# A change to a kernel

A Trainium2 kernel in Tile for eight cores. Each change is traced through the code before it is run; then its result is given, and at the end why.

## The inputs

From the reference program:

~~~python
kernel_name = 'mk_adj_preln_d2_adj_r2_d45499'
_drawn_inputs = setup_float32
def setup_float32(seed: int=0):
    np.random.seed(seed)
    _w = jnp.asarray
    def _rec_inputs():
        import jax
        import jax.numpy as jnp
        _gk = jax.random.key(0)
        x = -8.776e-05 + 1 * jax.random.normal(jax.random.fold_in(_gk, 1), (10000, 128), jnp.float32)
        _a = jax.random.bernoulli(jax.random.fold_in(_gk, 2), 0.0016, (10000, 10000))
        _a = jnp.logical_or(_a, jnp.eye(10000, dtype=bool))
        _af = _a.astype(jnp.float32)
        _af = _af * jax.random.uniform(jax.random.fold_in(_gk, 3), (10000, 10000), jnp.float32, 0.05, 1)
        adj = _af
        return (x, adj)
    x, adj = _rec_inputs()
    def _L0_gnn_setup():
        import jax, jax.numpy as jnp
        import numpy as np
        N_USER = 10000
        N_ITEM = 10000
        HID = 128
        key = jax.random.key(0)
        k1, k2, k3, k4, k5, k6, k7 = jax.random.split(key, 7)
        scale = 1.0 / np.sqrt(HID)
        return {'user_feat': jax.random.normal(k1, (N_USER, HID), dtype=jnp.float32), 'item_feat': jax.random.normal(k2, (N_ITEM, HID), dtype=jnp.float32), 'adj': jax.random.uniform(k3, (N_USER, N_ITEM), dtype=jnp.float32), 'W_item': jax.random.uniform(k4, (HID, HID), dtype=jnp.float32, minval=-scale, maxval=scale), 'b_item': jax.random.uniform(k5, (HID,), dtype=jnp.float32, minval=-scale, maxval=scale), 'W_user': jax.random.uniform(k6, (HID, HID), dtype=jnp.float32, minval=-scale, maxval=scale), 'b_user': jax.random.uniform(k7, (HID,), dtype=jnp.float32, minval=-scale, maxval=scale)}
    _L0_gnn_all = _L0_gnn_setup()
    _L0_gnn_in = {k: v for k, v in _L0_gnn_all.items() if k in ('item_feat', 'W_item', 'b_item', 'W_user', 'b_user')}
    del _L0_gnn_all
    def _L1_gnn_setup():
        import jax, jax.numpy as jnp
        import numpy as np
        key = jax.random.key(0)
        k1, k2, k3, k4 = jax.random.split(key, 4)
        N, F_in, F_out = (4096, 128, 128)
        x = jax.random.normal(k1, (N, F_in), dtype=jnp.float32)
        adj = jax.random.uniform(k2, (N, N), dtype=jnp.float32)
        lim = 1.0 / np.sqrt(F_in)
        W = jax.random.uniform(k3, (F_out, F_in), dtype=jnp.float32, minval=-lim, maxval=lim)
        b = jax.random.uniform(k4, (F_out,), dtype=jnp.float32, minval=-lim, maxval=lim)
        return {'x': x, 'adj': adj, 'W': W, 'b': b}
    _L1_gnn_all = _L1_gnn_setup()
    _L1_gnn_in = {k: v for k, v in _L1_gnn_all.items() if k in ('W', 'b')}
    del _L1_gnn_all
    return {'x': x, 'adj': adj, 'L0_gnn_item_feat': _L0_gnn_in['item_feat'], 'L0_gnn_W_item': _L0_gnn_in['W_item'], 'L0_gnn_b_item': _L0_gnn_in['b_item'], 'L0_gnn_W_user': _L0_gnn_in['W_user'], 'L0_gnn_b_user': _L0_gnn_in['b_user'], 'L1_gnn_W': _L1_gnn_in['W'], 'L1_gnn_b': _L1_gnn_in['b']}
def setup_float32(seed=0):
    import zlib
    import numpy as np
    out = dict(_drawn_inputs(seed))
    spreads = {}
    factors = {}
    for name, (base, spread) in spreads.items():
        noise = np.random.default_rng([zlib.crc32(name.encode()), seed]).standard_normal(out[name].shape)
        drawn = base * np.exp(spread * noise) if base else spread * noise
        out[name] = jnp.asarray(drawn.astype(out[name].dtype))
    for name, factor in factors.items():
        out[name] = (out[name] * factor).astype(out[name].dtype)
    return out
def setup_inputs():
    return {k: jnp.asarray(v).astype(jnp.bfloat16) for k, v in setup_float32(0).items()}
~~~

## The kernel

This version passes the check below.

~~~python
import contextlib
from concourse import mybir
from concourse.masks import make_identity
BF16 = mybir.dt.bfloat16
F32 = mybir.dt.float32
U32 = mybir.dt.uint32
ACT = mybir.ActivationFunctionType
ALU = mybir.AluOpType
F = 128
RP = 1250
G = 10
NROW = [128] * 9 + [98]
NK = [8] * 9 + [7]
EPS = 1e-5
GROUPS = [list(range(8))]
BANKS = [[0, 1, 2, 3], [4, 5, 6, 7], [8, 9]]
ORDER = [0, 4, 8, 1, 5, 2, 6, 3, 7, 9]
CHUNKS = [(0, 1), (2, 3), (4,), (5, 6), (7, 8), (9,)]
N_BIG = 23
EARLY = [2, 14, 15, 16, 16, 17, 18, 18, 18, 0]
AHEAD = [0, 4, 4, 4, 4, 0, 0, 0, 0, 0]
HOLD = [0] * 7 + [6, 15, 0]
BEFORE = 17
LAG = [2, 2, 2, 2, 2, 1, 1, 1, 1, 1]
N_SMALL = 14
def input_shard_spec():
    rows = ("core_a", "core_b", "hbm")
    return {"x": (rows, None), "adj": (rows, None)}
def kernel(tc, ins, outs):
    nc = tc.nc
    x, adj, item = ins["x"], ins["adj"], ins["L0_gnn_item_feat"]
    ov = outs[0].rearrange("(r n) f -> r n f", r=8)
    mine = [nc.dram_tensor(f"mine{g}", [16, NK[g] * F], BF16) for g in range(G)]
    mo = [nc.dram_tensor(f"mo{g}", [n, F], BF16) for g, n in enumerate(NROW)]
    with (
        tc.sbuf_pool(name="const", bufs=1) as cp,
        tc.sbuf_pool(name="adjb", bufs=N_BIG) as apb,
        tc.sbuf_pool(name="adjs", bufs=N_SMALL) as aps,
        tc.sbuf_pool(name="stage", bufs=3) as sp,
        tc.sbuf_pool(name="work", bufs=2) as wp,
        tc.psum_pool(name="acc0", bufs=2) as pa0,
        tc.psum_pool(name="acc1", bufs=1) as pa1,
        tc.psum_pool(name="psm", bufs=1) as psm,
    ):
        sup = cp.tile([128, 79, F], BF16, name="sup")
        itm = cp.tile([128, 79, F + 2], BF16, name="itm")
        with contextlib.ExitStack() as es:
            es.enter_context(tc.manual_schedule())
            def load(g, h):
                t = sp.tile([128, 2, 2500], BF16, name="stg")
                base = 128 * g + 64 * h
                n = min(64, RP - base)
                if n == 64:
                    av = adj[base:base + 64, :].rearrange("(b r) (q c) -> q r b c", b=2, q=4)
                    for b in (((0,), (1,)) if (g, h) == (0, 0) else ((0, 1),)):
                        for q in range(4):
                            nc.sync.dma_start(out=t[32 * q:32 * q + 32, b[0]:b[-1] + 1, :],
                                              in_=av[q][:, b[0]:b[-1] + 1, :])
                else:
                    nc.gpsimd.memset(t[:, 1, :].bitcast(U32), 0)
                    av = adj[base:base + 32, :].rearrange("r (q c) -> q r c", q=4)
                    aw = adj[base + 32:base + n, :].rearrange("r (q c) -> q r c", q=4)
                    for q in range(4):
                        nc.sync.dma_start(out=t[32 * q:32 * q + n - 32, 1, :], in_=aw[q])
                    for q in range(4):
                        nc.sync.dma_start(out=t[32 * q:32 * q + 32, 0, :], in_=av[q])
                return t
            def new_tiles():
                return [(apb if len(c) > 1 else aps).tile([128, 4 * len(c), 128], U32,
                                                          name="adjB" if len(c) > 1 else "adjS") for c in CHUNKS]
            def flip(t, tiles, j, h, b, n):
                m = 64 * h + 32 * b
                c = CHUNKS[j]
                off = 64 * c[0]
                u = t[:, b:b + n, :].bitcast(U32).rearrange("p b (s u) -> p b s u", s=2)
                if j in (2, 5):
                    w = 4 if j == 2 else 3
                    nc.vector.transpose(
                        tiles[j][:, 0:w, m:m + 32 * n].rearrange("p t (b m) -> p b t m", b=n),
                        u[:, :, :, off:off + 16 * w].rearrange("p b s (c t) -> p b t s c", t=w))
                    if j == 5:
                        nc.vector.transpose(
                            tiles[5][:, 3, :].bitcast(BF16)[:, m:m + 32 * n].rearrange("p (b m) -> p b m", b=n),
                            t[:, b:b + n, :].rearrange("p b (s v) -> p b s v", s=2)[:, :, :, 1234:1250])
                else:
                    for i in range(n):
                        nc.vector.transpose(
                            tiles[j][:, :, m + 32 * i:m + 32 * i + 32],
                            u[:, i, :, off:off + 128].rearrange("p s (g c t) -> p g t s c", g=2, c=16, t=4))
            def lhs(tiles, k):
                if k == 78:
                    return tiles[5][:, 3, :].bitcast(BF16)[:, 0:128]
                c, i = k // 8, k % 8
                j = next(j for j, cc_ in enumerate(CHUNKS) if c in cc_)
                b = 4 * (c - CHUNKS[j][0]) + i // 2
                return tiles[j][:, b, :].bitcast(BF16).rearrange("p (m e) -> p m e", e=2)[:, :, i % 2]
            def slots(cols):
                return [k for c in cols for k in range(8 * c, 8 * c + NK[c])]
            adjT = {}
            st0 = [load(0, 0), load(0, 1)]
            iv = item.rearrange("(r o) f -> r o f", r=8)
            def load_item(g, eng):
                k = 8 if g < 9 else 6
                eng.dma_start(
                    out=sup[:, 8 * g:8 * g + k, :],
                    in_=iv[:, 128 * g:128 * g + 16 * k, :].rearrange("r (c k) f -> r c (k f)", k=k))
            xt = cp.tile([128, G, F], BF16, name="xt")
            nc.vector.memset(xt[:, 9, :], 0.0)
            nc.scalar.dma_start(out=xt[:, 0:9, :], in_=x[0:1152, :].rearrange("(g p) f -> p g f", p=128))
            nc.scalar.dma_start(out=xt[0:98, 9, :], in_=x[1152:1250, :])
            ident = cp.tile([128, 128], BF16, name="ident")
            make_identity(nc, ident[:])
            ones = cp.tile([128, 128], BF16, name="ones")
            nc.gpsimd.memset(ones[:], 1.0 / 128)
            epst = cp.tile([128, 1], F32, name="epst")
            nc.gpsimd.memset(epst[:], EPS)
            wld, bias = {}, {}
            def load_w(wn):
                wld[wn] = cp.tile([128, 128], BF16, name=f"ld{wn}")
                nc.gpsimd.dma_start(out=wld[wn][:], in_=ins[wn][:, :])
            def load_b(bn):
                t = cp.tile([128, F], BF16, name=f"B{bn}")
                nc.gpsimd.dma_start(out=t[:], in_=ins[bn].rearrange("(o f) -> o f", o=1)[:, :].to_broadcast([128, F]))
                bias[bn] = t
            for wn in ("L0_gnn_W_user", "L0_gnn_W_item", "L1_gnn_W"):
                load_w(wn)
            load_b("L0_gnn_b_user")
            for g in range(4):
                load_item(g, nc.gpsimd)
            for g in range(4, G):
                load_item(g, nc.sync)
            nc.sync.dma_start(out=sup[:, 78, :], in_=iv[:, 1234:1250, :])
            for bn in ("L0_gnn_b_item", "L1_gnn_b"):
                load_b(bn)
            zero = cp.tile([128, 512], BF16, name="zero")
            nc.gpsimd.memset(zero[:], 0.0)
            nc.gpsimd.dma_start(out=mine[9][:, :], in_=zero[0:112, 0:128])
            def transposed(src, dst):
                pt = psm.tile([128, 128], BF16, name="ptr")
                nc.tensor.transpose(pt[:], src, ident[:])
                nc.scalar.copy(dst, pt[:])
            wT = {}
            for wn in wld:
                wT[wn] = cp.tile([128, 128], BF16, name=f"T{wn}")
                transposed(wld[wn][:], wT[wn][:])
            acc1 = [pa1.tile([128, len(b), F], F32, name=f"accb{i}") for i, b in enumerate(BANKS)]
            slot = {g: (acc1[i], j) for i, b in enumerate(BANKS) for j, g in enumerate(b)}
            for i, b in enumerate(BANKS):
                nc.tensor.matmul(acc1[i][:].rearrange("p j f -> p (j f)"), zero[:, 0:128], zero[:, 0:128 * len(b)],
                                 start=True, stop=True, skip_group_check=True)
            nc.vector.memset(itm[:, 0:78, F:F + 2], 1.0)
            tiles = new_tiles()
            adjT[0] = tiles
            def copy_item(g):
                k = 8 if g < 9 else 6
                nc.vector.tensor_copy(itm[:, 8 * g:8 * g + k, 0:F], sup[:, 8 * g:8 * g + k, :])
            mv0 = cp.tile([128, G, 2], F32, name="mv0")
            rs0 = cp.tile([128, G], F32, name="rs0")
            nm0 = cp.tile([128, G], F32, name="nm0")
            def stats(lo, hi):
                for g in range(lo, hi):
                    st = wp.tile([128, 6], F32, name="bst")
                    nc.vector.bn_stats(st[:], xt[:, g, :])
                    nc.vector.bn_aggr(mv0[:, g, :], st[:])
            stats(0, G)
            nc.scalar.activation(rs0[:], mv0[:, :, 1], ACT.Sqrt, bias=epst[:])
            def flips(bs, js):
                for b in bs:
                    for j in js:
                        flip(st0[b // 2], tiles, j, b // 2, b % 2, 1)
            flips((0,), range(6))
            nc.vector.reciprocal(rs0[:], rs0[:])
            nc.vector.scalar_tensor_tensor(nm0[:], mv0[:, :, 0], -1.0, rs0[:], ALU.mult, ALU.mult)
            flips((1,), range(6))
            copy_item(0)
            copy_item(1)
            flips((2, 3), range(6))
            for g in range(2, 8):
                copy_item(g)
            copy_item(8)
            copy_item(9)
            valid = cp.tile([128, 1], F32, name="valid")
            nc.vector.tensor_reduce(valid[:], ident[:].rearrange("p (a b) -> p a b", b=16)[:, :, 14:16],
                                    mybir.AxisListType.XY, ALU.add)
            nc.vector.tensor_scalar(itm[:, 78, 0:F], sup[:, 78, :], valid[:], None, ALU.mult)
            nc.vector.tensor_copy(itm[:, 78, F:F + 1], valid[:])
            def layer0_mm(g, acc, cols):
                for k in slots(cols):
                    nc.tensor.matmul(acc[:], lhs(adjT[g], k), itm[:, k, 0:F + 1], start=(k == 0), stop=(k == 78))
            done = set()
            def layer1(r, c):
                bank, j = slot[r]
                done.add((r, c))
                for k in slots([c]):
                    nc.tensor.matmul(bank[:, j, :], lhs(adjT[r], k), sup[:, k, :],
                                     start=False, stop=(k == 78), skip_group_check=True)
            xs = cp.tile([128, G, F], F32, name="xs")
            dis = cp.tile([128, G], F32, name="dis")
            def warm(n):
                for _ in range(n):
                    nc.tensor.matmul(acc1[1][:].rearrange("p j f -> p (j f)"), zero[:, 0:128], zero[:, :],
                                     start=False, stop=False, skip_group_check=True)
            user = cp.tile([128, G, F], BF16, name="user")
            def user_act(lo, hi):
                for g in range(lo, hi):
                    nc.scalar.activation(user[:, g, :], xt[:, g, :], ACT.Relu, bias=nm0[:, g:g + 1], scale=rs0[:, g:g + 1])
            def user_mm(lo, hi):
                n = hi - lo
                pt = psm.tile([128, 4, 128], BF16, name="ptr")
                for i in range(n):
                    nc.tensor.transpose(pt[:, i, :], user[:, lo + i, :], ident[:])
                t = wp.tile([128, 4, 128], BF16, name="hTu", bufs=1)
                nc.scalar.copy(t[:, 0:n, :], pt[:, 0:n, :])
                warm(4)
                pu = psm.tile([128, 4, F], F32, name="ps")
                for i in range(n):
                    nc.tensor.matmul(pu[:, i, :], ones[:], bias["L0_gnn_b_user"][:], start=True, stop=False)
                    nc.tensor.matmul(pu[:, i, :], t[:, i, :], wT["L0_gnn_W_user"][:], start=False, stop=True)
                nc.scalar.copy(user[:, lo:hi, :], pu[:, 0:n, :])
            user_act(0, G)
            warm(6)
            for lo in (0, 4, 8):
                user_mm(lo, min(lo + 4, G))
            def self_loop(g, sd):
                bank, j = slot[g]
                nc.tensor.matmul(bank[:, j, :], ident[:], sd[:], start=False, stop=False, skip_group_check=True)
            pend = []
            def take(seq, n):
                for _ in range(min(n, len(seq))):
                    f, a = seq.pop(0)
                    f(*a)
            exchange = contextlib.ExitStack()
            cc = exchange.enter_context(tc.collective(replica_groups=GROUPS, shared_outs=[sup[:]], sems=G))
            last = None
            for g in range(G):
                fl = []
                if g == 0:
                    acc = pa0.tile([128, F + 1], F32, name="acc")
                    layer0_mm(0, acc, range(G))
                else:
                    acc = nxt
                    layer0_mm(g, acc, range(AHEAD[g - 1], G))
                if g + 1 < G:
                    nxt = pa0.tile([128, F + 1], F32, name="acc")
                if g + 1 < G:
                    s0, s1 = last or (load(g + 1, 0), load(g + 1, 1))
                    adjT[g + 1] = nt = new_tiles()
                    fl = [(flip, (s0, nt, j, 0, b, 1)) for j in (0, 1, 3, 4) for b in (0, 1)]
                    fl += [(flip, (s0, nt, j, 0, 0, 2)) for j in (2, 5)]
                    fl += [(flip, (s1, nt, j, 1, b, 1)) for j in (0, 1) for b in (0, 1)]
                    fl += [(flip, (s1, nt, 2, 1, 0, 2))]
                    fl += [(flip, (s1, nt, j, 1, b, 1)) for j in (3, 4) for b in (0, 1)]
                    fl += [(flip, (s1, nt, 5, 1, 0, 2))]
                todo = [(layer1, (r, c)) for c in range(G) for r in range(G)
                        if (r, c) not in done and max(r, c + LAG[g]) <= g]
                if g == 9:
                    todo = sorted(todo, key=lambda p: ORDER.index(p[1][0]))[0:BEFORE]
                ag = wp.tile([128, F], BF16, name="ag")
                nc.scalar.copy(ag[:], acc[:, 0:F])
                rsum = wp.tile([128, 1], F32, name="rsum")
                nc.scalar.copy(rsum[:], acc[:, F:F + 1])
                dg = wp.tile([128, 128], BF16, name="dg")
                nc.scalar.activation(dg[:], ident[:], ACT.Copy, scale=rsum[:])
                if g == 7:
                    last = (load(9, 0), load(9, 1))
                take(pend, 1)
                take(todo, 1)
                agT = wp.tile([128, 128], BF16, name="agT")
                transposed(ag[:], agT[:])
                take(todo, 1)
                py = psm.tile([128, F], F32, name="py")
                nc.tensor.matmul(py[:], ident[:], user[:, g, :], start=True, stop=False)
                nc.tensor.matmul(py[:], dg[:], bias["L0_gnn_b_item"][:], start=False, stop=False)
                nc.tensor.matmul(py[:], agT[:], wT["L0_gnn_W_item"][:], start=False, stop=True)
                take(todo, 1)
                take(fl, EARLY[g])
                x1 = xs[:, g, :]
                nc.vector.scalar_tensor_tensor(x1, py[:], 0.0, xt[:, g, :], ALU.max, ALU.add)
                isz = wp.tile([128, 1], F32, name="isz")
                nc.vector.tensor_scalar(isz[:], rsum[:], -1.0, None, ALU.is_equal)
                st = wp.tile([128, 6], F32, name="bst")
                nc.vector.bn_stats(st[:], x1)
                sq = wp.tile([128, 2], F32, name="sq")
                nc.vector.scalar_tensor_tensor(sq[:, 0:1], rsum[:], 1.0, isz[:], ALU.add, ALU.add)
                mv = wp.tile([128, 2], F32, name="bmv")
                nc.vector.bn_aggr(mv[:], st[:])
                nc.vector.tensor_scalar(sq[:, 1:2], mv[:, 1:2], EPS, None, ALU.add)
                rt = wp.tile([128, 2], F32, name="rt")
                nc.scalar.activation(rt[:], sq[:], ACT.Sqrt)
                take(fl, 1)
                ri = wp.tile([128, 2], F32, name="ri")
                nc.vector.reciprocal(ri[:], rt[:])
                nm = wp.tile([128, 1], F32, name="nm")
                nc.vector.scalar_tensor_tensor(nm[:], mv[:, 0:1], -1.0, ri[:, 1:2], ALU.mult, ALU.mult)
                nc.vector.scalar_tensor_tensor(dis[:, g:g + 1], isz[:], 0.0, ri[:, 0:1], ALU.is_equal, ALU.mult)
                hr = wp.tile([128, F], BF16, name="hr")
                nc.scalar.activation(hr[:], x1, ACT.Relu, bias=nm[:], scale=ri[:, 1:2])
                take(todo, min(5, len(todo) - 1))
                if g == 0:
                    warm(9)
                layer0_mm(g + 1, nxt, range(AHEAD[g]))
                hT = wp.tile([128, 128], BF16, name="hT")
                transposed(hr[:], hT[:])
                if todo:
                    take(todo, 1)
                ps = psm.tile([128, F], F32, name="ps")
                nc.tensor.matmul(ps[:], ones[:], bias["L1_gnn_b"][:], start=True, stop=False)
                nc.tensor.matmul(ps[:], hT[:], wT["L1_gnn_W"][:], start=False, stop=True)
                if g == 0:
                    warm(10)
                sd = wp.tile([128, F], BF16, name="sd")
                nc.scalar.activation(sd[:], ps[:], ACT.Copy, scale=dis[:, g:g + 1])
                pend = [(self_loop, (g, sd))]
                if g < 9:
                    nc.gpsimd.dma_start(out=mine[g][:, :].rearrange("c (k f) -> (c k) f", k=8), in_=sd[:])
                else:
                    nc.gpsimd.dma_start(out=mine[g][:, 0:6 * F].rearrange("c (k f) -> c k f", k=6), in_=sd[0:96, :])
                    nc.gpsimd.dma_start(out=mine[g][14:16, 6 * F:7 * F], in_=sd[96:98, :])
                dst = sup[:, 8 * g:8 * g + NK[g], :].rearrange("p k f -> p (k f)")
                inc = cc.remote_dma_broadcast_einops(dst, mine[g][:, :], remote_sem=cc.sems[g],
                                                     repeat="R c f -> S (R c) f")
                cc.wait_inc(cc.sems[g], inc, acquire=[dst])
                take(fl, 99)
                take(todo, len(todo) - HOLD[g])
            take(pend, 1)
            exchange.close()
            co = es.enter_context(tc.collective(replica_groups=GROUPS, shared_outs=[itm[:]], sems=G, stream="out"))
            for r in ORDER:
                for c in range(G):
                    if (r, c) not in done:
                        layer1(r, c)
                bank, j = slot[r]
                n = NROW[r]
                fo = xt[:, r, :]
                nc.vector.scalar_tensor_tensor(fo, bank[:, j, :], dis[:, r:r + 1], xs[:, r, :], ALU.mult, ALU.add)
                nc.scalar.dma_start(out=mo[r][:, :], in_=xt[0:n, r, :])
                e = 8 if n == 128 else 7
                box = itm[:, :, :].rearrange("p k f -> p (k f)")[0:8 * n // e, 1024 * r:1024 * r + e * F]
                inc = co.remote_dma_broadcast_einops(
                    box, mo[r][:, :].rearrange("(c e) f -> c (e f)", e=e),
                    remote_sem=co.sems[r], repeat="R c f -> S (R c) f")
                co.wait_inc(co.sems[r], inc, acquire=[box])
                nc.sync.dma_start(
                    out=ov[:, 128 * r:128 * r + n, :].rearrange("r (c e) f -> r c (e f)", e=e), in_=box)
~~~

## The check

Each version is built for the chip and then run in the instruction-level simulator with its race detector on. The run must end, and the outputs must be finite and agree with the reference within bounds. A version can fail by a data race, a semaphore race, a deadlock, NaN or inf, wrong values, a read of memory that it has not written, or a refusal by the build. The simulator fills memory that was never written with NaN and refuses most reads of bytes that still belong to an earlier tile. Tile gives a tile its slot at its first write; tiles of one tag take their slots in the order in which the code first writes them, while other ready work may be reordered; a deadlock over slots is found when the kernel is built.

## Change 1, to the kernel above

~~~diff
--- before.py
+++ after.py
@@ -17,9 +17,11 @@
 ORDER = [0, 4, 8, 1, 5, 2, 6, 3, 7, 9]
 CHUNKS = [(0, 1), (2, 3), (4,), (5, 6), (7, 8), (9,)]
 N_BIG = 23
-EARLY = [2, 14, 15, 16, 16, 17, 18, 18, 18, 0]
-AHEAD = [0, 4, 4, 4, 4, 0, 0, 0, 0, 0]
-HOLD = [0] * 7 + [6, 15, 0]
+EARLY = [2, 14, 15, 16, 16, 17, 18, 18, 99, 0]
+AHEAD = [0, 4, 4, 4, 4, 4, 0, 0, 10, 0]
+FILL = [1] * 10
+MID = [5] * 8 + [0, 5]
+HOLD = [0] * 7 + [6, 99, 0]
 BEFORE = 17
 LAG = [2, 2, 2, 2, 2, 1, 1, 1, 1, 1]
 N_SMALL = 14
@@ -254,7 +256,7 @@
                 todo = [(layer1, (r, c)) for c in range(G) for r in range(G)
                         if (r, c) not in done and max(r, c + LAG[g]) <= g]
                 if g == 9:
-                    todo = sorted(todo, key=lambda p: ORDER.index(p[1][0]))[0:BEFORE]
+                    todo = sorted(todo, key=lambda p: (p[1][1] == 8, ORDER.index(p[1][0])))[0:BEFORE]
                 ag = wp.tile([128, F], BF16, name="ag")
                 nc.scalar.copy(ag[:], acc[:, 0:F])
                 rsum = wp.tile([128, 1], F32, name="rsum")
@@ -264,15 +266,15 @@
                 if g == 7:
                     last = (load(9, 0), load(9, 1))
                 take(pend, 1)
-                take(todo, 1)
+                take(todo, FILL[g])
                 agT = wp.tile([128, 128], BF16, name="agT")
                 transposed(ag[:], agT[:])
-                take(todo, 1)
+                take(todo, FILL[g])
                 py = psm.tile([128, F], F32, name="py")
                 nc.tensor.matmul(py[:], ident[:], user[:, g, :], start=True, stop=False)
                 nc.tensor.matmul(py[:], dg[:], bias["L0_gnn_b_item"][:], start=False, stop=False)
                 nc.tensor.matmul(py[:], agT[:], wT["L0_gnn_W_item"][:], start=False, stop=True)
-                take(todo, 1)
+                take(todo, FILL[g])
                 take(fl, EARLY[g])
                 x1 = xs[:, g, :]
                 nc.vector.scalar_tensor_tensor(x1, py[:], 0.0, xt[:, g, :], ALU.max, ALU.add)
@@ -295,14 +297,14 @@
                 nc.vector.scalar_tensor_tensor(dis[:, g:g + 1], isz[:], 0.0, ri[:, 0:1], ALU.is_equal, ALU.mult)
                 hr = wp.tile([128, F], BF16, name="hr")
                 nc.scalar.activation(hr[:], x1, ACT.Relu, bias=nm[:], scale=ri[:, 1:2])
-                take(todo, min(5, len(todo) - 1))
+                take(todo, min(MID[g], len(todo) - 1))
                 if g == 0:
                     warm(9)
                 layer0_mm(g + 1, nxt, range(AHEAD[g]))
                 hT = wp.tile([128, 128], BF16, name="hT")
                 transposed(hr[:], hT[:])
                 if todo:
-                    take(todo, 1)
+                    take(todo, FILL[g])
                 ps = psm.tile([128, F], F32, name="ps")
                 nc.tensor.matmul(ps[:], ones[:], bias["L1_gnn_b"][:], start=True, stop=False)
                 nc.tensor.matmul(ps[:], hT[:], wT["L1_gnn_W"][:], start=False, stop=True)
@@ -321,7 +323,7 @@
                                                      repeat="R c f -> S (R c) f")
                 cc.wait_inc(cc.sems[g], inc, acquire=[dst])
                 take(fl, 99)
-                take(todo, len(todo) - HOLD[g])
+                take(todo, max(0, len(todo) - HOLD[g]))
             take(pend, 1)
             exchange.close()
             co = es.enter_context(tc.collective(replica_groups=GROUPS, shared_outs=[itm[:]], sems=G, stream="out"))
@@ -333,12 +335,17 @@
                 n = NROW[r]
                 fo = xt[:, r, :]
                 nc.vector.scalar_tensor_tensor(fo, bank[:, j, :], dis[:, r:r + 1], xs[:, r, :], ALU.mult, ALU.add)
+                flat = itm[:, :, :].rearrange("p k f -> p (k f)")
+                if r == ORDER[-1]:
+                    box = flat[0:n, 1024 * r:1024 * r + 8 * F].rearrange("p (r f) -> p r f", r=8)
+                    inc = co.remote_dma_broadcast_einops(box, xt[0:n, r, :], remote_sem=co.sems[r],
+                                                         repeat="R p f -> S p R f")
+                    co.wait_inc(co.sems[r], inc, acquire=[box])
+                    nc.sync.dma_start(out=ov[:, 128 * r:128 * r + n, :].rearrange("r p f -> p r f"), in_=box)
+                    continue
                 nc.scalar.dma_start(out=mo[r][:, :], in_=xt[0:n, r, :])
-                e = 8 if n == 128 else 7
-                box = itm[:, :, :].rearrange("p k f -> p (k f)")[0:8 * n // e, 1024 * r:1024 * r + e * F]
-                inc = co.remote_dma_broadcast_einops(
-                    box, mo[r][:, :].rearrange("(c e) f -> c (e f)", e=e),
-                    remote_sem=co.sems[r], repeat="R c f -> S (R c) f")
+                box = flat[:, 1024 * r:1024 * r + 8 * F]
+                inc = co.remote_dma_broadcast_einops(box, mo[r][:, :].rearrange("(c e) f -> c (e f)", e=8),
+                                                     remote_sem=co.sems[r], repeat="R c f -> S (R c) f")
                 co.wait_inc(co.sems[r], inc, acquire=[box])
-                nc.sync.dma_start(
-                    out=ov[:, 128 * r:128 * r + n, :].rearrange("r (c e) f -> r c (e f)", e=e), in_=box)
+                nc.sync.dma_start(out=ov[:, 128 * r:128 * r + n, :].rearrange("r (c e) f -> r c (e f)", e=8), in_=box)
~~~

### Trace

1. The diff in order.
 - Constants: `EARLY[8]` 18 to 99; `AHEAD[5]` 0 to 4, `AHEAD[8]` 0 to 10; new `FILL` (all 1), `MID` (5, but 0 at g=8); `HOLD[8]` 15 to 99. These touch tags adjB, adjS, stg and acc.
 - g=9 sort key: column 8 goes last.
 - `take(todo, 1)` becomes `FILL[g]` in four places; 5 becomes `MID[g]`.
 - The last take is clamped with `max(0, ...)`.
 - Output: row block 9 goes straight from `xt` to `itm` as [98, 8, 128], without `mo[9]`; the other blocks use e=8.

2. Are flips emitted before the matmuls that read them? `fl` has 8+2+4+1+4+1 = 20 entries. `range(4)` uses chunks 0 and 1, whose flips are entries 0 to 3 (s0) and 10 to 13 (s1), so 14 are needed. At g=5, `EARLY` is 17 and one more follows before `layer0_mm(6, nxt, range(4))`. At g=8, `range(10)` needs all 20, and `take(fl, 99)` emits 20 before `x1`. Every lhs tile is written ahead of its reader.

3. Does each accumulator see each k once? For g=6, `range(4)` runs at g=5 and `range(AHEAD[5], G)` = 4..9 at g=6, with start at k=0 and stop at k=78. For g=9, all 79 slots run at g=8, and `range(10, 10)` adds none before `nc.scalar.copy(ag[:], acc[:, 0:F])`. At g=9, `layer0_mm(10, nxt, range(0))` loops over nothing, so `adjT[10]` is not looked up. Tag acc has 2 buffers: row 9's takes row 7's slot, last read in g=7. Banks stay 2+3+3 = 8.

4. Could slots run out at g=8, now that fewer layer1 calls precede row 9's matmuls? Run the lists.
 - Through g=6 all is drained: c≤5, r≤6.
 - g=7: (7,0)..(7,5) and (0,6)..(7,6), 14 entries. Takes of 3+5+1 = 9 leave 5; `HOLD` 6 takes 0 more. Done: columns 0..5 for rows 0..7, and (0..2, 6).
 - g=8: six for row 8 (c=0..5), (3..8, 6), (0..8, 7): 21. Three run before the flips, none at `MID`, one after `layer0_mm(9)`, and none at the end since max(0, 17-99) = 0.

5. Big tiles: 36 belong to rows 0..8 and row 9 asks for 4 more, 40 against `N_BIG` 23, so 17 must be released. Before g=8 these are finished: chunk 0 rows 0..7 (8), chunk 1 rows 0..7 (8), chunk 3 (columns 5, 6) rows 0..2 (3), 19 in total. Live tiles are 36-19+4 = 21. Small tiles: 20 against 14, so 6 releases; chunk 2 (column 4) of rows 0..7 gives 8. All these releases sit on PE ahead of the matmuls that wait for row 9's flips, so no cycle through PE forms.

6. Row 6 at g=5, where PE now also runs ahead: 28 big tiles need 5 releases. At the end of g=4 columns 0..2 of rows 0..4 are done, so chunk 0 gives 5; the three fills at g=5 add chunk 0 of row 5. Smalls total 14 for rows 0..6, equal to `N_SMALL`. The slots are there before `layer0_mm(6, ...)`.

7. Staging has 3 buffers. At g=7 row 8 holds two; `load(9, 0)` takes the third, and `load(9, 1)` waits for s0 of row 8, whose ten flips are within `EARLY[7]` = 18. Those flips depend on no later PE work. At g=8 `last` supplies both. Not touched by 99.

8. Can PE and VectorE wait on each other at g=8? VectorE runs 20 flips, then `x1` from py. PE issues py's three matmuls before `layer0_mm(9)`, which needs the flips only. `transposed(hr[:], hT[:])` follows on PE and needs VectorE's statistics, which need py. No edge leads back from a flip to that transpose. The column 8 broadcast is only later in time, and nothing in these PE instructions reads column 8.

9. g=9 list: which entries make the first 17? With column 8 last: row 0 (0,7); row 4 (c 6,7); row 8 (c 4..7); row 1 (1,7); row 5 two; row 2 one; row 6 two; row 3 two; row 7 two. That is 1+2+4+1+2+1+2+2+2 = 17, exactly `BEFORE`. Takes of 3+5+1 leave 8 for the closing take. Column 7 arrived through `cc.wait_inc` at g=7. The final loop runs every pair absent from `done`, and c=9 is last per row. Sums get each term once; only fp32 order differs.

10. Does a reordered layer1 damage another group's PSUM? All use `start=False`; by the PSUM page of the Trainium skill a matmul without the first flag adds where the bit is set. The zero matmuls with `start=True` set the bits over each bank once at setup, and no later start falls in those banks; acc, py and ps are separate tiles. Closed.

11. Blocks r≠9: `e` was 8 for n=128, and `0:8*n//e` was 0:128, so `flat[:, 1024*r:1024*r+1024]` is the same box. The row of `itm` is 79*130 = 10270 elements; the highest end is 10240.

12. Block 9: box is partitions 0..97, elements 9216..10239, as [98, 8, 128]. The source `xt[0:98, 9, :]` is [98, 128], written by the preceding VectorE instruction. With "R p f -> S p R f", sender R fills box[:, R, :] on every receiver; eight senders fill all 8 columns, so every byte read out is written. The output view `ov[:, 1152:1250, :]` as p r f is [98, 8, 128] and puts rank R's row p in place. Partition comes from dim 0 on both SBUF sides, as the SBUF page demands. BF16 on both sides, so no cast.

13. Ordering of that transfer: `co.wait_inc(co.sems[r], inc, acquire=[box])` precedes the sync DMA; sems[9] is used only here. Does the box overlap another block's? Block 7 ends at 8192 and block 8 at 9216, so no. Does a remote write meet a late reader of `itm`? The last reader is `layer0_mm(9)`, now earlier, and `co` is entered after it with `shared_outs=[itm[:]]`. `xt[:, 9, :]` has no later writer, so the source stays stable. `mo[9]` is neither written nor read. The helper's body is not printed; nothing in its printed calls rules out an SBUF source, and the debugging page of the Trainium skill describes remote DMAs sent from SBUF.

14. Weighing: flips, slots (21 of 23 big), accumulators and the sort all close with numbers. The riskiest new access is the SBUF-to-SBUF broadcast of `xt[0:n, r, :]` into the [98, 8, 128] box; `co.wait_inc(..., acquire=[box])` and matching shapes close it. The forecast is a pass, with a little doubt left on the helper accepting that source and pattern.

Verdict before the run: it passes the check (chance of passing: 84 in 100).

### Result

The version passed the check.

## Why change 1 passed

A near version read memory that it had not written, or went out of bounds:

~~~text
concourse.bass_interp.WorkerFailure: Worker process crashed during simulation: 1 (exit code 1), 2 (exit code 1), 3 (exit code 1), 4 (exit code 1), 5 (exit code 1), 6 (exit code 1), 7 (exit code 1), 8 (exit code 1)
Worker 1 raised RuntimeError: Attempt to read data for sbuf tensor adjB_2194 (id: 231) accessed memory that's potentially conflicting with
- adjB_1691 (line 70, id: 185)
(The other workers' errors are in this exception's `raised`, and on stderr.)
~~~

From that version to this one:

~~~diff
--- before.py
+++ after.py
@@ -18,7 +18,8 @@
 CHUNKS = [(0, 1), (2, 3), (4,), (5, 6), (7, 8), (9,)]
 N_BIG = 23
-EARLY = [2, 14, 15, 16, 16, 17, 18, 18, 14, 0]
+EARLY = [2, 14, 15, 16, 16, 17, 18, 18, 99, 0]
 AHEAD = [0, 4, 4, 4, 4, 4, 0, 0, 10, 0]
-FILL = [1] * 8 + [0, 1]
+FILL = [1] * 10
+MID = [5] * 8 + [0, 5]
 HOLD = [0] * 7 + [6, 99, 0]
 BEFORE = 17
@@ -256,5 +257,5 @@
                         if (r, c) not in done and max(r, c + LAG[g]) <= g]
                 if g == 9:
-                    todo = sorted(todo, key=lambda p: ORDER.index(p[1][0]))[0:BEFORE]
+                    todo = sorted(todo, key=lambda p: (p[1][1] == 8, ORDER.index(p[1][0])))[0:BEFORE]
                 ag = wp.tile([128, F], BF16, name="ag")
                 nc.scalar.copy(ag[:], acc[:, 0:F])
@@ -297,5 +298,5 @@
                 hr = wp.tile([128, F], BF16, name="hr")
                 nc.scalar.activation(hr[:], x1, ACT.Relu, bias=nm[:], scale=ri[:, 1:2])
-                take(todo, min(5 * FILL[g], len(todo) - 1))
+                take(todo, min(MID[g], len(todo) - 1))
                 if g == 0:
                     warm(9)
~~~

The version holds because every flip of row 9 is written before a matmul reads it. At g=8 `layer0_mm(g + 1, nxt, range(AHEAD[g]))` with `AHEAD[8] = 10` reads all ten columns, hence all six chunk tiles and both halves. The row's flips are 20 entries of `fl`, and `EARLY[8] = 99` emits all of them in `take(fl, EARLY[g])`, ahead of that call.

The near version had the same `AHEAD` but `EARLY[8] = 14`; `take(fl, 1)` made 15. The five entries left were the s1 flips of chunks 3 and 4 (two each) and of chunk 5; they came only with `take(fl, 99)`, after the matmuls. Columns 64 to 127 of those tiles were unwritten when read. The message says so: a read of `adjB_2194` met bytes of `adjB_1691`, an earlier tile of that slot. Which chunk `adjB_2194` is, the message does not say; chunk 3 is likely, being read first.

The rule comes from the stated check: most reads of bytes that still belong to an earlier tile are refused, and only an emitted write makes them the new tile's. `FILL`, `MID` and the sort key move layer1 calls and do not change which flips are out. The 17 big releases needed for all 40 big tiles, row 9's 4 included, come from 19 tiles finished by the end of g=7.

The trace in hindsight. The forecast was right. Step 2 decided it: it counted 20 entries in `fl` and set them against the 20 that `range(10)` needs, the very count the near version missed by five. Recounts agree: 14 entries in `todo` at g=7 and 21 at g=8, 19 big releases against 17 needed, exactly 17 entries at g=9, and 10240 of 10270 elements. Step 13 rested on the unprinted broadcast helper; the pass settles its doubt about the SBUF source for the builder and simulator, while a chip is not run.

To carry over. When a change moves a consumer loop earlier over more columns, as `AHEAD[8]` does here, count the queued producer entries emitted before it, including those for the second half of each tile.
